# A change to a kernel

A Trainium2 kernel in raw Bass. Each change is traced through the code before it is run; then its result is given, and at the end why.

## The inputs

From the reference program:

~~~python
kernel_name = 'mk_gnn_preln_d2_gnn_r8_d3d61d'
~~~

The reference program's inputs, by name, type and shape:

~~~text
x: float32 [1250, 1024]
src: int32 [20000]
dst: int32 [20000]
edge_weight: float32 [20000]
L0_gnn_wenc: float32 [500, 1024]
L0_gnn_benc: float32 [500]
L0_gnn_wdec: float32 [1024, 500]
L0_gnn_bdec: float32 [1024]
L0_gnn_conv_weight: float32 [500, 500]
L0_gnn_lin_weight: float32 [500, 500]
L1_gnn_W: float32 [1024, 1024]
L1_gnn_b: float32 [1024]
~~~

## The kernel

This version passes the check below. Parts that the changes do not touch are left out, as marked.

~~~python
from contextlib import ExitStack
import concourse.bass as bass
from concourse import mybir
ALU = mybir.AluOpType
ACT = mybir.ActivationFunctionType
AX = mybir.AxisListType.X
F32 = mybir.dt.float32
F32R = mybir.dt.float32r
F16 = mybir.dt.float16
BF16 = mybir.dt.bfloat16
I32 = mybir.dt.int32
N = 1250
E = 20000
DIM = 1024
EMB = 500
PB = 125
NB = 10
FB = 4
KB = 8
NG = 5
GN = 250
NWIN = 250
WD = 5
WE = 128
STEP = 8
NSAMP = E // STEP
KEYS = WD * NB
GB = 2
BATCH = 4 * GB
HW = NWIN // 2 + 1
NBATCH = (NWIN + BATCH - 1) // BATCH
NU = NWIN // WD
EPS = 1e-5
GSCALE = 1024.0
MAGIC = 12582912.0
CH = E // PB
SCRATCH = 4096
NXN = 6
NHOT = 3
WARM = 60
BANKS = [(0, 0, 500), (1, 500, 1000), (2, 1000, 1250)]
SBUF0 = 4224
R1 = 5984
RA = R1 + 13120
A_SLOT = 10016
RC = RA + NG * A_SLOT
RH = RC + 25024
H_SLOT = 8000
RW = RH + NG * H_SLOT
RZ = RW + 32000
Z_SLOT = 16000
RN = RZ + 2 * Z_SLOT
RX = RN + 4064
RG = RW + NB * 4096
RB = RG + NB * 4096
REND = 225152
QUART = 8192
UNIT = 2016
RFREE = R1 + 7 * QUART
ORDER = (5, 2, 1, 6, 3, 4, 7)
TERMS = {5: ((0, 0, -1), (0, 1, 1)), 2: ((1, 0, 1), (1, 1, -1)), 1: ((0, 0, 1), (1, 1, 1)), 6: ((1, 1, 1),),
         3: ((0, 1, 1), (1, 1, 1)), 4: ((0, 0, 1), (1, 0, 1)), 7: ((0, 0, 1),)}
FINAL = ((3, 0, 1), (3, 1, 1), (4, 1, 0), (7, 0, 0))
class Signal:
    def __init__(self, sem, events, by=1):
        self.sem = sem
        self.by = by
        self.events = list(events)
        self.values = {e: (i + 1) * by for i, e in enumerate(self.events)}
        self.n = 0
    def at(self, *event):
        return self.sem, self.values[event]
    def up(self, *event):
        assert self.events[self.n] == event, (self.events[self.n], event)
        self.n += 1
        return self.sem, self.by
class Steps:
    def __init__(self, sem):
        self.sem = sem
        self.n = 0
    def up(self):
        self.n += 1
        return self.sem, 1
    def now(self):
        return self.sem, self.n
def f32(ap):
    return ap.bitcast(F32)
def build(nc, x, src, dst, ew, dst_s, sd_rows, w_rows, wenc, benc, conv, lin, wdec, W, b, out):
    ctx = ExitStack()
    def sem(name):
        return ctx.enter_context(nc.semaphore(name))
    def signal(name, events, by=1):
        return Signal(sem(name), events, by)
    def at(name, offset, shape, dt):
        return nc.alloc_sbuf_tensor_at(name, shape, dt, offset=SBUF0 + offset)
    small_at = [0]
    def small(name, shape, dt, width):
        n = width
        for s in shape[1:]:
            n *= s
        o = small_at[0]
        small_at[0] += -(-n // 32) * 32
        assert small_at[0] <= R1, small_at
        return at(name, o, shape, dt)
# ... lines 105 to 131 left out
    C = at("C", RC, [128, NB, N], F16)
# ... lines 133 to 165 left out
    h2lo = at("h2lo", RW + 20000, [128, NB, EMB], F32R)
    Ahi = [at(f"Ahi_{i}", RX + i * A_SLOT, [128, NB, GN], F32R) for i in range(2)]
    oulo = [at("oulo_0", R1, [128, FB, GN], F32R)] + hlo[:NG - 1]
    ouhi = [at("ouhi_0", R1 + 4000, [128, FB, GN], F32R)] + hhi[:NG - 1]
    wd32 = at("wd32", RA, [128, FB, DIM], F32)
    wdlo = at("wdlo", RA, [128, FB, DIM], F32R)
    wdhi = at("wdhi", RA + 2 * A_SLOT, [128, FB, DIM], F32R)
    x1 = at("x1", RW, [128, NB, DIM], F32)
    ghi = [at(f"ghi_{i}", RG + i * 4096, [128, DIM], F16) for i in range(NB)]
    glo = [at(f"glo_{i}", RG + i * 4096 + 2048, [128, DIM], F16) for i in range(NB)]
    bb = at("bb", RB, [128, DIM], F32)
    t32o = [RB + 4096, RB + 6144, R1 + 8192, R1 + 10240]
    t32 = [at(f"t32_{i}", t32o[i], [128, 512], F32) for i in range(4)]
    U32 = [at(f"U32_{u}", RH + u * H_SLOT, [128, KB, GN], F32) for u in range(NG)]
    Ulo = [at(f"Ulo_{u}", RH + u * H_SLOT, [128, KB, GN], F32R) for u in range(NG)]
    RQ = RFREE + 3 * UNIT
    raw_at = {"B11": R1, "B22": R1 + QUART, "B12": R1 + 2 * QUART, "B21": R1 + 3 * QUART, "S1": R1 + 4 * QUART,
              "S6": R1 + 5 * QUART, "S7": R1 + 6 * QUART}
    B32 = {name: at(f"{name}_32", o, [128, 4, 512], F32) for name, o in raw_at.items()}
    B_OF = {5: "B22", 2: "B11", 1: "S1", 6: "S6", 3: "B12", 4: "B21", 7: "S7"}
    Blo = {m: at(f"Blo_{m}", raw_at[B_OF[m]], [128, 4, 512], F32R) for m in ORDER}
    bhi_at = {5: RW, 2: RW + QUART, 1: RW + 2 * QUART, 6: RW + 3 * QUART, 3: RW + 4 * QUART, 4: RQ, 7: RQ + QUART}
    Bhi = {m: at(f"Bhi_{m}", bhi_at[m], [128, 4, 512], F32R) for m in ORDER}
    late = [RFREE + i * UNIT for i in range(3)] + [RQ + 2 * QUART + i * UNIT for i in range(4)]
    s_at = {5: RB, 2: RB + UNIT, 1: late[4], 6: late[5], 7: late[6]}
    S32 = {m: at(f"S32_{m}", o, [128, 4, PB], F32) for m, o in s_at.items()}
    Slo = {m: at(f"Slo_{m}", o, [128, 4, PB], F32R) for m, o in s_at.items()}
    Shi = [at(f"Shi_{i}", o, [128, 4, PB], F32R) for i, o in enumerate([RB + 2 * UNIT, RB + 3 * UNIT] + late[:4])]
    x1b = at("x1b", RG, [128, NB, DIM], F32)
    assert late[6] + UNIT <= RH and RB + 4 * UNIT <= REND
    gi_d = at("gi_d", RX, [128, N], F32)
    go_d = at("go_d", RX + 5024, [128, 4, N], BF16)
    go_s = at("go_s", RX + 15040, [128, 128], BF16)
    ge_f = at("ge_f", RX + 15296, [128, 5, CH], F32)
    gz = at("gz", RX + 18496, [128, 512], BF16)
    ge_i = at("ge_i", R1, [128, 2, CH], I32)
    ge_w = at("ge_w", R1 + 1280, [128, CH], F32)
    ge_b = at("ge_b", R1 + 1920, [128, CH], BF16)
    g_clo = at("g_clo", R1 + 2560, [128, NB, PB], F16)
    g_clt = at("g_clt", R1 + 5120, [128, NB, PB], F16)
    clt = [at(f"clt_{i}", RFREE + i * 2528, [128, NB, PB], F16) for i in range(2)]
    assert RFREE + 2 * 2528 <= RC
    ps_all = ctx.enter_context(nc.psum_tensor("ps", [128, 8, 512], F32))
    ps = [ps_all[:, i, :] for i in range(8)]
    rows_d = nc.dram_tensor("rows_scratch", (2, N), F32).ap()
    dinv_d = nc.dram_tensor("dinv_scratch", (1, N), F32).ap()
    x1_d = nc.dram_tensor("x1_scratch", (NB, PB, DIM), F32).ap()
    clo_d = nc.dram_tensor("clo_scratch", (NB, PB, NB * PB), F16).ap()
    SLOTS = [("enc", g, f) for g in range(NG) for f in range(FB)] + [("conv", k) for k in range(NB)]
    NE = NG * FB
    SPLIT = 4 * GN // WD // BATCH
    def hot_tile(i):
        return i % NHOT if i < SPLIT else (2, 0)[(i - SPLIT) % 2]
    def hot_before(i):
        same = [j for j in range(i) if hot_tile(j) == hot_tile(i)]
        return same[-1] if same else None
    hots = [[] for _ in SLOTS]
    for s in range(6, len(SLOTS) - 2):
        want = -(-NBATCH * (s - 5) // (len(SLOTS) - 8))
        hots[s] = list(range(sum(len(h) for h in hots), want))
    adjs = [[]] + hots[:-1]
    assert [i for h in hots for i in h] == list(range(NBATCH))
    turn_at = {2: 2, 3: 2, 4: 6, 5: 7, 6: 9, 7: 10, 8: 13, 9: 14}
    V_SUMS = (0, 1, 2, 4)
    def windows_of(i):
        return range(i * BATCH, min(NWIN, (i + 1) * BATCH))
    chunks = []
    for k in range(NB):
        js = list(range(k + 1, NB))
        chunks += [(k, js[i:i + 4]) for i in range(0, len(js), 4)]
    turns = {}
    for g in range(NG):
        for fo in range(FB):
            if (2, 2) <= (g, fo) <= (4, 1):
                turns[g, fo] = [chunks.pop(0) for _ in range(2) if chunks]
    assert not chunks
    SEQ = [("u", u, k) for u in range(NG) for k in range(KB)] + [("w", u, m) for u in range(NG) for m in ORDER]
    bank8 = {item: (2 + n) % 8 for n, item in enumerate(SEQ)}
    before8 = {item: SEQ[n - 8] if n >= 8 else None for n, item in enumerate(SEQ)}
    def turn_bank(k, h):
        return 5 - h if k in (1, 3) else 6 + h
    def agg_bank(g, fo):
        return (g * FB + fo) % 6
    def dec_bank(k, c):
        return (2 * k + c) % 6
    def one(n):
        return [(i,) for i in range(n)]
    GF = [(g, f) for g in range(NG) for f in range(FB)]
    KC = [(k, c) for k in range(NB) for c in range(2)]
# ... lines 255 to 266 left out
    d_B = {name: signal(f"d_{name}", [()], 16) for name in ("B22", "B11", "B12", "B21")}
    d_out = signal("d_out", [(u, half, c, i) for u in range(NG) for m, half, c in FINAL if (u, m) != (NG - 1, ORDER[-1])
                               for i in range(2)], 16)
    made_p = signal("made_p", [("identf0",), ("identf",), ("thr",), ("iota",)])
# ... lines 271 to 278 left out
    NORMS = [(0, 2), (2, 4), (4, 6), (6, 8), (8, 10)]
# ... lines 280 to 282 left out
    BH = [(k, h) for k in range(NB) for h in range(2)]
# ... lines 284 to 339 left out
    u_done = signal("u_done", [e[1:] for e in SEQ if e[0] == "u"])
    u_put = signal("u_put", [e[1:] for e in SEQ if e[0] == "u"])
    bias_ok = signal("bias_ok", one(NB))
    Bsum_ok = signal("Bsum_ok", [(m,) for m in (1, 6, 7, 3, 4)])
    Bhi_ok = signal("Bhi_ok", [(m,) for m in ORDER])
    Blo_ok = signal("Blo_ok", [(m,) for m in ORDER])
    W_SEQ = [e[1:] for e in SEQ if e[0] == "w"]
    S_ok = signal("S_ok", [(u, m) for u in range(NG) for m in (5, 2, 1, 6, 7)])
    Shi_ok = signal("Shi_ok", W_SEQ)
    Slo_ok = signal("Slo_ok", W_SEQ)
    w_done = signal("w_done", W_SEQ)
    term_ok = signal("term_ok", [(u, m, n) for u, m in W_SEQ for n in range(len(TERMS[m]))])
    LAST = W_SEQ[-1]
    half_done = signal("half_done", [()])
# ... lines 354 to 357 left out
    def last_term(u, m):
        return term_ok.at(u, m, len(TERMS[m]) - 1)
    g_made = signal("g_made", one(2))
    g_in = signal("g_in", one(3), 16)
    g_full, g_empty = sem("g_full"), sem("g_empty")
    g_sums = signal("g_sums", [(k, what) for k in range(NB) for what in ("sum", "turn0", "turn1")])
    g_take = signal("g_take", [(k, what) for k in range(NB) for what in ("lo", "turn0", "turn1")])
    g_put = signal("g_put", one(NB), 16)
    g_dq = signal("g_dq", [()])
    clt_in = [signal(f"clt_in{i}", [("v", k) for k in range(i, NB, 2)] + [("u", u) for u in range(NG)], 16)
              for i in range(2)]
    clt_used = signal("clt_used", [("v", k) for k in range(NB)] + [("u", u) for u in range(NG)])
    vs, As, gs = Steps(sem("vector_step")), Steps(sem("scalar_step")), Steps(sem("general_step"))
    def sync(q):
        def load_xn(k):
            q.dma_start(xn[k % NXN][:, :], x[k]).then_inc(*d_xn[k % NXN].up(k))
        def load_we(f):
            q.dma_start(we32[f][:, :, :], wenc[f]).then_inc(*d_we[f].up())
# ... lines 376 to 396 left out
        with q.If(general > 0):
            q.wait_ge(*win_done.at(NWIN - 1))
            q.wait_ge(*conv_done.at(NB - 1))
            q.wait_ge(*edge_ok.at())
            for i, (dest, s_ap) in enumerate(((ge_i[0:PB, 0, :], src), (ge_i[0:PB, 1, :], dst), (ge_w[0:PB, :], ew))):
                q.dma_start(dest, s_ap.rearrange("(p c) -> p c", c=CH)).then_inc(*g_in.up(i))
            for k in range(NB):
                q.wait_ge(*g_take.at(k, "turn1"))
                q.dma_start(clo_d[k], g_clt[0:PB].rearrange("p a c -> p (a c)")).then_inc(*g_put.up(k))
            q.wait_ge(*g_put.at(NB - 1))
        q.wait_ge(*dinv_ok.at())
# ... lines 408 to 414 left out
        q.dma_start(wd32[:, :, :], wdec).then_inc(*d_wd.up())
        q.wait_ge(*agg_done.at(NG - 1, FB - 1))
        for k in range(NB):
            q.dma_start(x1[:, k, :], x[k]).then_inc(*d_x1[k].up("x"))
        q.dma_start(bb[0:PB, :], b.to_broadcast([PB, DIM])).then_inc(*d_bb.up())
        def load_clt(i, *event):
            q.dma_start(clt[i][0:PB].rearrange("p a c -> p (a c)"), clo_d[event[-1] * 2 + i if event[0] == "u" else event[-1]]
                        ).then_inc(*clt_in[i].up(*event))
        with q.If(general > 0):
            for k in range(NB):
                if k >= 2:
                    q.wait_ge(*clt_used.at("v", k - 2))
                load_clt(k % 2, "v", k)
        q.wait_ge(*dec_done.at(NB - 1, 1))
        q.wait_ge(*glo_p.at(NB - 2, 1))
# ... lines 430 to 432 left out
        for k in range(NB):
            q.wait_ge(*bias_ok.at(k))
            q.dma_start(x1_d[k], x1[0:PB, k, :]).then_inc(*d_x1[k].up("away"))
        with q.If(general > 0):
            for u in range(NG):
                for i in range(2):
                    q.wait_ge(*(clt_used.at("u", u - 1) if u else clt_used.at("v", NB - 1)))
                    load_clt(i, "u", u)
        q.wait_ge(*u_done.at(NG - 1, KB - 1))
        for k in range(NB):
            q.wait_ge(*d_x1[k].at("away"))
            q.dma_start(x1b[0:PB, k, :], x1_d[k]).then_inc(*d_x1[k].up("biased"))
        for u in range(NG):
            for m, half, c in FINAL:
                k, cs = 2 * u + half, slice(512 * c, 512 * c + 512)
                if (u, m) == LAST:
                    break
                q.wait_ge(*term_ok.at(u, m, [t[:2] for t in TERMS[m]].index((half, c))))
                for i, (r0, r1) in enumerate(((0, 120), (120, PB))):
                    q.dma_start(out[k * PB + r0:k * PB + r1, cs], x1b[r0:r1, k, cs]).then_inc(*d_out.up(u, half, c, i))
        k = 2 * (NG - 1)
# ... lines 454 to 461 left out
    def gpsimd(p):
# ... lines 463 to 473 left out
        def gather(t):
            p.wait_ge(*row_ok.at(t))
            where = bass.IndirectOffsetOnAxis(ap=row_i[0:HW, t:t + 1], axis=0)
            p.indirect_dma_start(sdw[0:HW, t].rearrange("p a e -> p (a e)"), None, sd_rows, where
                                 ).then_inc(*d_gat[2 * t].up())
            p.indirect_dma_start(ww[0:HW, t, :], None, w_rows, where).then_inc(*d_gat[2 * t + 1].up())
# ... lines 480 to 501 left out
        for k in range(NB - 1):
            for c in range(2):
                p.wait_ge(*t32_ok.at(k, c))
                cs = slice(512 * c, 512 * c + 512)
                p.tensor_tensor(glo[k][0:PB, cs], t32[(2 * k + c) % 4][0:PB, :], ghi[k][0:PB, cs], ALU.subtract
                                ).then_inc(*glo_p.up(k, c))
        def quarter(u, i, j):
            return U32[u][:, 4 * j:4 * j + 4, i * PB:i * PB + PB]
        def row_sum(u, m):
            one_of, other, op = {5: ((0, 0), (0, 1), ALU.add), 2: ((1, 0), (1, 1), ALU.add), 1: ((0, 0), (1, 1), ALU.add),
                                 6: ((1, 0), (0, 0), ALU.subtract), 7: ((0, 1), (1, 1), ALU.subtract)}[m]
            if u:
                p.wait_ge(*w_done.at(u - 1, m))
            p.tensor_tensor(S32[m][:, :, :], quarter(u, *one_of), quarter(u, *other), op).then_inc(*S_ok.up(u, m))
        def row_lo(u, m):
            i = {3: 0, 4: 1}.get(m)
            of = S32[m][:, :, :] if i is None else quarter(u, i, i)
            o_ap = Slo[m][:, :, :] if i is None else Ulo[u][:, 4 * i:4 * i + 4, i * PB:i * PB + PB]
            p.wait_ge(*Shi_ok.at(u, m))
            p.tensor_tensor(o_ap, of, f32(Shi[W_SEQ.index((u, m)) % 6][:, :, :]), ALU.subtract).then_inc(*Slo_ok.up(u, m))
        p.wait_ge(*Blo_ok.at(3))
        p.wait_ge(*bias_ok.at(NB - 1))
        for u in range(NG):
            p.wait_ge(*u_put.at(u, KB - 1))
            row_sum(u, 5)
            row_sum(u, 2)
            row_lo(u, 5)
            if u == 0:
                row_lo(u, 2)
                p.wait_ge(*u_done.at(NG - 1, KB - 1))
                row_sum(u, 1)
                row_sum(u, 6)
            else:
                row_sum(u, 1)
                row_lo(u, 2)
                row_sum(u, 6)
# ... lines 538 to 541 left out
    def scalar(a):
        a.wait_ge(*made_v.at("ones"))
        a.activation(col["sq"][:, 0:1], onesf[:, 0:1], ACT.Sigmoid)
        def count_samples(i):
            if i == 0:
                a.wait_ge(*spread.at())
                a.wait_ge(*made_v.at("thr_half"))
            else:
                a.wait_ge(*counted.at(0))
            a.activation(junk[0:HW], ps_all[0:HW, 0:5, 0:500], ACT.Sign, scale=-1.0, bias=thr_half[0:HW, i:i + 1],
                         accum_out=cnt[0:HW, i:i + 1]).then_inc(*counted.up(i))
        def block_mean(k):
            a.wait_ge(*d_xn[k % NXN].at(k))
            a.activation(wide[0:PB, 0], xn[k % NXN][0:PB, :], ACT.Copy, scale=1.0 / DIM,
                         accum_out=mv[0:PB, k, 0:1]).then_inc(*sums_ok.up(k, "mean"))
        def block_var(k):
            a.wait_ge(*sums_ok.at(k, "mean"))
            a.activation(wide[0:PB, 1], xn[k % NXN][0:PB, :], ACT.Square, scale=-1.0, bias=mv[0:PB, k, 0:1],
                         accum_out=mv[0:PB, k, 1:2]).then_inc(*sums_ok.up(k, "var"))
        def wenc_hi(f):
            a.wait_ge(*d_we[f].at())
            a.activation(wehi[f][:, :, :], we32[f][:, :, :], ACT.Copy).then_inc(*whi_a.up(f))
        def z_relu(k, h):
            kw = dict(scale=col["rstd"][0:PB, k:k + 1], bias=col["nb"][0:PB, k:k + 1])
            part = xn[k % NXN][0:PB, 512 * h:512 * h + 512]
            a.wait_ge(*norm_ok.at(norm_of[k]))
            a.activation(part, part, ACT.Relu, **kw).then_inc(*relu_a.up(k, h))
        def z_hi(k, h):
            g, i = divmod(k, 2)
            a.wait_ge(*z_turned.at(k, h))
            if g >= 2:
                a.wait_ge(*enc_done.at(g - 2, FB - 1))
            a.activation(zhi[g % 2][:, 4 * h:4 * h + 4, i * PB:i * PB + PB],
                         ps[turn_bank(k, h)][:, 0:4 * PB].rearrange("p (k n) -> p k n", n=PB), ACT.Relu
                         ).then_inc(*zhi_ok.up(k, h))
        def enc_sigmoid(s):
            g, f = SLOTS[s][1:]
            a.wait_ge(*enc_done.at(g, f))
            if s == 0:
                a.wait_ge(*d_be.at())
            a.activation(h32[g][0:PB, f, :], ps[s % 3][0:PB, 0:GN], ACT.Sigmoid, bias=benc_t[0:PB, f:f + 1])
            if f == 0 and g < NG - 1:
                a.wait_ge(*one_row.at(g))
            a.activation(hhi[g][0:PB, f, :], ps[s % 3][0:PB, 0:GN], ACT.Sigmoid, bias=benc_t[0:PB, f:f + 1]
                         ).then_inc(*hhi_ok.up(g, f))
        def adj_evac(u):
            bank = 3 + u % 3
            v = ps[bank][0:PB, 0:500].rearrange("p (w x l a) -> p x a w l", w=WD, x=2, l=WD, a=NB)
            g, d0 = divmod(u * 25, GN)
            a.wait_ge(*win_done.at(u * WD + WD - 1))
            a.activation(C[0:PB, :, u * 25:u * 25 + 25].rearrange("p a (w l) -> p a w l", w=WD), v[:, 0], ACT.Copy)
            a.activation(A32[g][0:PB, :, d0:d0 + 25].rearrange("p a (w l) -> p a w l", w=WD), v[:, 1], ACT.Copy
                         ).then_inc(*A_put.up(u))
        def conv_evac_hi(k):
            a.wait_ge(*conv_done.at(k))
            a.activation(h2hi[0:PB, k, :], ps[(NE + k) % 3][0:PB, 0:EMB], ACT.Copy).then_inc(*h2hi_ok.up(k))
        count_samples(0)
        count_samples(1)
# ... lines 600 to 608 left out
        for s, slot in enumerate(SLOTS):
# ... lines 610 to 651 left out
            if s in (17, 18):
                js = slice(2 * s - 34, 2 * s - 32)
                a.wait_ge(*d_cv.at())
                a.activation(cvhi[:, js, :], cv32[:, js, :], ACT.Copy).then_inc(*cvhi_ok.up(s - 17))
            if s == 19:
                a.wait_ge(*d_lin.at())
                a.activation(lnhi[:, :, :], ln32[:, :, :], ACT.Copy).then_inc(*lnhi_ok.up())
            if slot[0] == "conv":
                conv_evac_hi(slot[1])
        def split_A(g, s0):
            if (g, s0) == (0, 0):
                a.wait_ge(*A_put.at(NU - 1))
                a.wait_ge(*settled.at())
                a.wait_ge(*conv_done.at(NB - 1))
            if g >= 2:
                a.wait_ge(*agg_done.at(g - 2, FB - 1))
            a.activation(Ahi[g % 2][0:PB, s0:s0 + 5, :], A32[g][0:PB, s0:s0 + 5, :], ACT.Copy).then_inc(*ahi_ok.up(g, s0))
        def agg_evac(g, fo):
            if (g, fo) == (0, 0):
                a.wait_ge(*one_row0.at())
            a.wait_ge(*agg_done.at(g, fo))
            a.activation(ouhi[g][0:PB, fo, :], ps[agg_bank(g, fo)][0:PB, 0:GN], ACT.Copy).then_inc(*ouhi_ok.up(g, fo))
        def degree(k):
            a.wait_ge(*diagC.at(k))
            if k >= 2:
                a.wait_ge(*deg_a.at(k - 2))
            a.activation(vjunk[0:PB, :], C[0:PB, k, :], ACT.Copy, accum_out=col["deg"][0:PB, k:k + 1]
                         ).then_inc(*deg_a.up(k))
        def turn_put(g, fo, n, k, js):
            bank = 6 + n
            put = ps[bank][0:PB, :].bitcast(F16).rearrange("p (j c) -> p j c", c=128)[:, :, 0:PB]
            m, j0, j1 = len(js), js[0], js[-1] + 1
            a.wait_ge(*turned.at(g, fo, n))
            a.activation(C[0:PB, j0:j1, k * PB:(k + 1) * PB], put[:, 0:m], ACT.Copy)
            a.activation(C[0:PB, k, j0 * PB:j1 * PB].rearrange("p (j c) -> p j c", j=m), put[:, m:2 * m], ACT.Copy
                         ).then_inc(*ct_ok.up(g, fo, n))
        split_A(0, 0)
        split_A(0, 5)
        for g in range(NG):
            for fo in range(FB):
# ... lines 692 to 697 left out
                if g == NG - 1:
                    if fo == 0:
                        a.wait_ge(*d_wd.at())
                    a.activation(wdhi[:, fo, :], wd32[:, fo, :], ACT.Copy).then_inc(*wdhi_ok.up(fo))
                for n, (k, js) in enumerate(turns.get((g, fo), ())):
                    turn_put(g, fo, n, k, js)
# ... lines 704 to 706 left out
        for half in range(2):
            a.wait_ge(*turned.at("d", half))
            for i in range(5):
                k = 5 * half + i
                ins = a.activation(C[0:PB, k, k * PB:(k + 1) * PB],
                                   ps[6 + half][0:PB, :].bitcast(F16)[:, i * 128:i * 128 + PB], ACT.Copy)
            ins.then_inc(*ct_ok.up("d", half))
        def norm2_root(k):
            a.wait_ge(*ve_ok.at(k))
            a.activation(col["sq"][0:PB, k:k + 1], col["ve"][0:PB, k:k + 1], ACT.Sqrt).then_inc(*sqk_ok.up(k))
        def norm2_apply(k):
            kw = dict(scale=col["sc2"][0:PB, k:k + 1], bias=col["nb2"][0:PB, k:k + 1])
            a.wait_ge(*nb2_ok.at(k))
            a.activation(ghi[k][0:PB, :], x1[0:PB, k, :], ACT.Relu, **kw).then_inc(*ghi_ok.up(k))
            for c in range(2):
                if k >= 2:
                    a.wait_ge(*glo_p.at(k - 2, c))
                a.activation(t32[(2 * k + c) % 4][0:PB, :], x1[0:PB, k, 512 * c:512 * c + 512], ACT.Relu, **kw
                             ).then_inc(*t32_ok.up(k, c))
        for k in range(NB):
            norm2_root(k)
            if k > 0:
                norm2_apply(k - 1)
        norm2_apply(NB - 1)
        def u_evac(u):
            for k in range(KB):
                a.wait_ge(*u_done.at(u, k))
                a.activation(U32[u][:, k, :], ps[bank8["u", u, k]][:, 0:GN], ACT.Copy).then_inc(*u_put.up(u, k))
        def W_hi(m):
            if m in (2, 5):
                a.wait_ge(*d_B[B_OF[m]].at())
            else:
                a.wait_ge(*Bsum_ok.at(m))
            if ORDER.index(m) < 5:
                for k in range(2 * ORDER.index(m), 2 * ORDER.index(m) + 2):
                    a.wait_ge(*d_x1[k].at("away"))
            a.activation(Bhi[m][:, :, :], B32[B_OF[m]][:, :, :], ACT.Copy).then_inc(*Bhi_ok.up(m))
        def row_hi(u, m):
            n = W_SEQ.index((u, m))
            if n >= 6:
                a.wait_ge(*w_done.at(*W_SEQ[n - 6]))
            if m in (3, 4):
                i = m - 3
                a.wait_ge(*u_put.at(u, KB - 1))
                of = U32[u][:, 4 * i:4 * i + 4, i * PB:i * PB + PB]
            else:
                a.wait_ge(*S_ok.at(u, m))
                of = S32[m][:, :, :]
            a.activation(Shi[n % 6][:, :, :], of, ACT.Copy).then_inc(*Shi_ok.up(u, m))
        for u in range(NG):
            u_evac(u)
            if u == 1:
                for m in (5, 2, 1):
                    W_hi(m)
            if u == 2:
                W_hi(6)
                W_hi(3)
            if u == 3:
                row_hi(0, 5)
                row_hi(0, 2)
        row_hi(0, 1)
        W_hi(4)
        row_hi(0, 6)
        W_hi(7)
        for n, (u, m) in enumerate(W_SEQ):
            if n >= 4:
                row_hi(u, m)
        k = 2 * (NG - 1)
        for i in range(2):
# ... lines 776 to 778 left out
    def vector(v):
# ... lines 780 to 789 left out
        def norm_stats(k):
            t = xn[k % NXN]
            v.wait_ge(*d_xn[k % NXN].at(k))
            v.bn_stats(stats[0:PB, k, 0, :], t[0:PB, 0:512])
            v.bn_stats(stats[0:PB, k, 1, :], t[0:PB, 512:1024]).then_inc(*x_seen.up(k))
            v.wait_ge(*x_seen.at(k))
            v.bn_aggr(mv[0:PB, k, :], stats[0:PB, k].rearrange("p a s -> p (a s)")).then_inc(*agg_ok.up(k))
        def find_windows(t):
            v.wait_ge(*counted.at(t))
            v.tensor_scalar(cnt[0:HW, t:t + 1], cnt[0:HW, t:t + 1], 0.5, NSAMP / 2 - 1.0, ALU.mult, ALU.add).then_inc(*vs.up())
            v.wait_ge(*vs.now())
            v.tensor_scalar(row_i[0:HW, t:t + 1], cnt[0:HW, t:t + 1], 0.0, None, ALU.max).then_inc(*row_ok.up(t))
        def with_eps(c0, c1, scale=1.0):
            return v.tensor_scalar(col["ve"][0:PB, c0:c1], mv[0:PB, c0:c1, 1], scale, EPS, ALU.mult, ALU.add)
# ... lines 804 to 829 left out
        def z_lo(k):
            g, i = divmod(k, 2)
            for h in range(2):
                o_ap = zlo[g % 2][:, 4 * h:4 * h + 4, i * PB:i * PB + PB]
                v.wait_ge(*zhi_ok.at(k, h))
                v.scalar_tensor_tensor(o_ap, ps[turn_bank(k, h)][:, 0:4 * PB].rearrange("p (k n) -> p k n", n=PB), 0.0,
                                       f32(zhi[g % 2][:, 4 * h:4 * h + 4, i * PB:i * PB + PB]), ALU.max, ALU.subtract
                                       ).then_inc(*zlo_ok.up(k, h))
        def wenc_lo(f):
            v.wait_ge(*(whi_a if f else whi_p).at(f))
            v.tensor_tensor(welo[f][:, :, :], we32[f][:, :, :], f32(wehi[f][:, :, :]), ALU.subtract).then_inc(*wlo_ok.up(f))
        def enc_lo(s):
            g, f = SLOTS[s][1:]
            v.wait_ge(*hhi_ok.at(g, f))
            v.tensor_tensor(hlo[g][0:PB, f, :], h32[g][0:PB, f, :], f32(hhi[g][0:PB, f, :]), ALU.subtract
                            ).then_inc(*hlo_ok.up(g, f))
# ... lines 846 to 854 left out
            def along(kind, width):
                return edge_k[:, kind, ws[0]:ws[-1] + 1].rearrange("p (q g) -> p q g", q=nq).unsqueeze(2).to_broadcast(
                    [128, nq, width, GB])
# ... lines 858 to 866 left out
        def conv_evac_lo(k):
            v.wait_ge(*h2hi_ok.at(k))
            v.tensor_tensor(h2lo[0:PB, k, :], ps[(NE + k) % 3][0:PB, 0:EMB], f32(h2hi[0:PB, k, :]), ALU.subtract
                            ).then_inc(*h2lo_ok.up(k))
        def edge_keys():
            src_i = sdw[0:HW, :, 0, :]
            K = [k[0:HW] for k in kf]
# ... lines 874 to 895 left out
        def edge_weights():
            K = [k[0:HW] for k in kf]
# ... lines 898 to 963 left out
        def last_lo():
            conv_evac_lo(NB - 2)
            conv_evac_lo(NB - 1)
# ... lines 967 to 1030 left out
        def split_A(g, s0):
            v.wait_ge(*ahi_ok.at(g, s0))
            v.tensor_tensor(Alo[g][0:PB, s0:s0 + 5, :], A32[g][0:PB, s0:s0 + 5, :], f32(Ahi[g % 2][0:PB, s0:s0 + 5, :]),
                            ALU.subtract).then_inc(*alo_ok.up(g, s0))
        def agg_evac(g, fo):
            v.wait_ge(*ouhi_ok.at(g, fo))
            v.tensor_tensor(oulo[g][0:PB, fo, :], ps[agg_bank(g, fo)][0:PB, 0:GN], f32(ouhi[g][0:PB, fo, :]), ALU.subtract
                            ).then_inc(*oulo_ok.up(g, fo))
# ... lines 1039 to 1078 left out
        with v.If(general > 0):
# ... lines 1080 to 1082 left out
            for j in range(3):
# ... lines 1084 to 1089 left out
                else:
                    ins.then_inc(*g_dq.up())
            v.wait_ge(*clt_used.at("v", NB - 1))
            v.tensor_reduce(col["dr"][0:PB, :], ps[7][0:PB, 0:30].rearrange("p (k j) -> p k j", j=3), AX, ALU.add
                            ).then_inc(*gs.up())
# ... lines 1095 to 1102 left out
        def residual(k, c):
            r = x1[0:PB, k, 512 * c:512 * c + 512]
            v.wait_ge(*d_x1[k].at("x"))
            v.wait_ge(*dec_done.at(k, c))
            v.tensor_tensor(r, r, ps[dec_bank(k, c)][0:PB, 0:512], ALU.add).then_inc(*x1_ok.up(k, c))
        def norm2_stats(k, c):
            v.wait_ge(*x1_ok.at(k, c))
            return v.bn_stats(stats[0:PB, k, c, :], x1[0:PB, k, 512 * c:512 * c + 512])
        def norm2_step(k, n):
            ks = slice(k, k + 1)
            y, t, t2, var, r, s2 = (col[name][0:PB, ks] for name in ("ry", "rt", "rt2", "ve", "rstd", "sc2"))
            if n == 0:
                v.wait_ge(*sqk_ok.at(k))
                v.reciprocal(y, col["sq"][0:PB, ks]).then_inc(*vs.up())
            else:
                v.wait_ge(*step_done[0])
# ... lines 1119 to 1126 left out
            if n == 5:
                v.tensor_scalar(s2, r, col["dinv"][0:PB, ks], GSCALE, ALU.mult, ALU.mult).then_inc(*vs.up())
            if n == 6:
                v.scalar_tensor_tensor(col["nb2"][0:PB, ks], mv[0:PB, k, 0:1], -1.0, s2, ALU.mult, ALU.mult
# ... lines 1131 to 1169 left out
        def W_sum(m, o, one_of, other, op):
            v.tensor_tensor(B32[o][:, :, :], B32[one_of][:, :, :], B32[other][:, :, :], op).then_inc(*Bsum_ok.up(m))
        def W_lo(m):
            v.wait_ge(*Bhi_ok.at(m))
            v.tensor_tensor(Blo[m][:, :, :], B32[B_OF[m]][:, :, :], f32(Bhi[m][:, :, :]), ALU.subtract
                            ).then_inc(*Blo_ok.up(m))
# ... lines 1176 to 1210 left out
    def tensor(t):
        def mm(o_ap, lhsT, rhs, start, stop):
            return t.matmul(o_ap, lhsT, rhs, start=start, stop=stop)
        def mm_loaded(o_ap, lhsT, rhs, stop):
            return t.add_instruction(mybir.InstMatmult(
                name=nc.get_next_instruction_name(), engine=mybir.EngineType.PE,
                ins=[t.lower_ap(rhs), t.lower_ap(lhsT, for_matmul_weights=True)], outs=[t.lower_ap(o_ap)],
                start_tensor_calc=False, stop_tensor_calc=stop, tile_size=(128, 128), tile_position=(0, 0), ldweights=False))
# ... lines 1219 to 1232 left out
        def share(n, of, ws):
            return ws[len(ws) * n // of:len(ws) * (n + 1) // of]
        def slot_bank(s):
            if s >= 3:
                b4 = SLOTS[s - 3]
                t.wait_ge(*(hhi_ok.at(*b4[1:]) if b4[0] == "enc" else h2lo_ok.at(b4[1])))
            return ps[s % 3]
# ... lines 1240 to 1244 left out
            def one_pass(k, kind, start, stop):
                if kind == "lw" and g == 0 and k == 0:
                    t.wait_ge(*wlo_ok.at(f))
                if kind == "hh" and f == 0 and k % 4 == 0:
                    t.wait_ge(*zhi_ok.at(2 * g + 1, k // 4))
                if kind == "lz" and f == 0 and k % 4 == 0:
                    t.wait_ge(*zlo_ok.at(2 * g + 1, k // 4))
                return mm(o_ap, (welo if kind == "lw" else wehi)[f][:, k, :], (zlo if kind == "lz" else zhi)[i][:, k, :],
                          start, stop)
# ... lines 1254 to 1265 left out
        def first_hi(f):
            o_ap = slot_bank(f)[0:PB, 0:GN]
            t.wait_ge(*(whi_a if f else whi_p).at(f))
            for k in range(KB):
                mm(o_ap, wehi[f][:, k, :], zhi[0][:, k, :], k == 0, False)
                mm(o_ap, wehi[f][:, k, :], zlo[0][:, k, :], False, False)
        def first_lo(f):
            t.wait_ge(*wlo_ok.at(f))
            for k in range(KB):
                ins = mm(ps[f % 3][0:PB, 0:GN], welo[f][:, k, :], zhi[0][:, k, :], False, k == KB - 1)
            ins.then_inc(*enc_done.up(0, f))
        def conv_block(s, ws):
# ... lines 1278 to 1283 left out
            for j in range(FB):
                L, H = hlo[g][0:PB, j, n0:n0 + PB], hhi[g][0:PB, j, n0:n0 + PB]
# ... lines 1286 to 1381 left out
        def agg_lin(g, fo):
# ... lines 1383 to 1392 left out
            for j in range(FB):
                H, L = hhi[g][0:PB, j, :], hlo[g][0:PB, j, :]
# ... lines 1395 to 1399 left out
        def agg_edges(g, fo):
            o_ap, fs = ps[agg_bank(g, fo)][0:PB, 0:GN], slice(fo * PB, fo * PB + PB)
            for k in range(NB):
                hi, lo = h2hi[0:PB, k, fs], h2lo[0:PB, k, fs]
                if k % 5 == 0 and fo == 0:
                    t.wait_ge(*ahi_ok.at(g, k))
                mm(o_ap, hi, Ahi[g % 2][0:PB, k, :], False, False)
                if k % 5 == 0 and fo == 0:
                    t.wait_ge(*alo_ok.at(g, k))
                mm(o_ap, hi, Alo[g][0:PB, k, :], False, False)
                ins = mm(o_ap, lo, Ahi[g % 2][0:PB, k, :], False, k == NB - 1)
            ins.then_inc(*agg_done.up(g, fo))
        def bank_of_turn(event, n):
            same = [e for e in turn_keys[:turn_keys.index(event)] if e[-1] == n]
            if same:
                t.wait_ge(*ct_ok.at(*same[-1]))
            return ps[6 + n][0:PB, :].bitcast(F16)
# ... lines 1417 to 1438 left out
        def degrees_extra():
            t.wait_ge(*g_dq.at())
            for k in range(NB):
                i = k % 2
                t.wait_ge(*clt_in[i].at("v", k))
                for d in range(NB):
                    ins = mm(ps[7][0:PB, 3 * k:3 * k + 3], clt[i][0:PB, d, :], dq[0:PB, d, :], d == 0, d == NB - 1)
                ins.then_inc(*clt_used.up("v", k))
        def decode():
            for k in range(NB):
                for c in range(2):
# ... lines 1450 to 1454 left out
                    for j in range(FB):
                        K = PB + 1 if j == 0 else PB
                        H, L = ouhi[g][0:K, j, ns], oulo[g][0:PB, j, ns]
# ... lines 1458 to 1466 left out
                    ins.then_inc(*dec_done.up(k, c))
        def bank_of(item):
            b4, bank = before8[item], bank8[item]
            if b4 is None:
                t.wait_ge(*(ct_ok.at("d", bank - 6) if bank >= 6 else x1_ok.at(*KC[18 + bank if bank < 2 else 12 + bank])))
            else:
                t.wait_ge(*(u_put.at(*b4[1:]) if b4[0] == "u" else last_term(*b4[1:])))
            return ps[bank]
        def u_mm(k, bank, u, d):
            o_ap, ct = bank[:, 0:GN], C[0:PB, d, u * GN:(u + 1) * GN]
            ks = slice(k * 128, (k + 1) * 128)
            if u == 0:
                t.wait_ge(*ghi_ok.at(d))
            mm(o_ap, ghi[d][0:PB, ks], ct, d == 0, False)
            if u == 0:
                t.wait_ge(*(glo_p.at(d, 1) if d < NB - 1 else glo_v.at(d, 1)))
            return mm(o_ap, glo[d][0:PB, ks], ct, False, d == NB - 1)
        def u_extra(u, ks, banks):
            for i in range(2):
                t.wait_ge(*clt_in[i].at("u", u))
            for k in ks:
                for i in range(2):
                    for d in range(NB):
                        for part in (ghi, glo):
                            ins = mm(banks[k][:, i * PB:(i + 1) * PB], part[d][0:PB, k * 128:(k + 1) * 128], clt[i][0:PB, d, :],
                                     False, False)
            if ks[-1] == KB - 1:
                ins.then_inc(*clt_used.up("u", u))
        def u_group(u, extra):
            if u == 0:
                for ks in (range(0, 6), range(6, 8)):
                    banks = {k: bank_of(("u", u, k)) for k in ks}
                    for d in range(NB - 1):
                        for k in ks:
                            u_mm(k, banks[k], u, d)
                    if extra:
                        u_extra(u, ks, banks)
                    for k in ks:
                        u_mm(k, banks[k], u, NB - 1).then_inc(*u_done.up(u, k))
                return
            for k in range(KB):
                bank = bank_of(("u", u, k))
                for d in range(NB - 1):
                    u_mm(k, bank, u, d)
                if extra:
                    u_extra(u, [k], {k: bank})
                u_mm(k, bank, u, NB - 1).then_inc(*u_done.up(u, k))
        def w_product(u, m):
            o_ap = bank_of(("w", u, m))[0:PB, 0:512]
            H = Shi[W_SEQ.index((u, m)) % 6]
            i = {3: 0, 4: 1}.get(m)
            L = Slo[m] if i is None else Ulo[u][:, 4 * i:4 * i + 4, i * PB:i * PB + PB]
            t.wait_ge(*Shi_ok.at(u, m))
            if u == 0:
                t.wait_ge(*Bhi_ok.at(m))
            for j in range(4):
                mm(o_ap, H[:, j, :], Bhi[m][:, j, :], j == 0, False)
            if u == 0:
                t.wait_ge(*Blo_ok.at(m))
            for j in range(4):
                mm(o_ap, H[:, j, :], Blo[m][:, j, :], False, False)
            t.wait_ge(*Slo_ok.at(u, m))
            for j in range(4):
                ins = mm(o_ap, L[:, j, :], Bhi[m][:, j, :], False, j == 3)
            ins.then_inc(*w_done.up(u, m))
        def last_product(u, m):
            H, L = Shi[W_SEQ.index((u, m)) % 6], Slo[m]
            n = len(SEQ) - 1
            banks = [bank_of(("w", u, m)), ps[(bank8["w", u, m] + 1) % 8]]
            t.wait_ge(*last_term(*SEQ[n - 7][1:]))
            t.wait_ge(*Shi_ok.at(u, m))
            t.wait_ge(*Slo_ok.at(u, m))
            for i, done in enumerate((half_done, w_done)):
                cs, bank = slice(256 * i, 256 * i + 256), banks[i]
                for j in range(4):
                    mm(bank[0:PB, cs], H[:, j, :], Bhi[m][:, j, cs], j == 0, False)
                    mm(bank[0:PB, cs], H[:, j, :], Blo[m][:, j, cs], False, False)
                    ins = mm(bank[0:PB, cs], L[:, j, :], Bhi[m][:, j, cs], False, j == 3)
                ins.then_inc(*(done.up() if i == 0 else done.up(u, m)))
        def u_and_w(extra):
            for u in range(NG):
                u_group(u, extra)
            for u, m in W_SEQ[:-1]:
                w_product(u, m)
            last_product(*LAST)
        def second_half(extra):
            aggregate()
            if extra:
                degrees_extra()
            decode()
            t.wait_ge(*ct_ok.at("d", 1))
            u_and_w(extra)
        with t.If(general == 0):
            second_half(False)
        for done in (agg_done, turned, dec_done, u_done, w_done, half_done):
            done.n = 0
        with t.Else():
# ... lines 1564 to 1567 left out
        def _(eng):
            sync(eng)
        @block.gpsimd
        def _(eng):
            gpsimd(eng)
        @block.scalar
        def _(eng):
            scalar(eng)
        @block.vector
        def _(eng):
            vector(eng)
        @block.tensor
        def _(eng):
            tensor(eng)
    ctx.close()
_INS = ("x", "src", "dst", "ew", "dst_s", "sd_rows", "w_rows", "wenc", "benc", "conv", "lin", "wdec", "W", "b")
# ... lines 1584 to 1589 left out
    def pad_rows(a, axis):
        width = [(0, 0)] * a.ndim
        width[axis] = (0, 128 - a.shape[axis])
        return np.pad(a, width)
    def windows(a, fill):
        a = np.pad(a, (0, WE), constant_values=fill)
        return a[np.arange(0, E, STEP)[:, None] + np.arange(WE)]
# ... lines 1597 to 1614 left out
def kernel(**inputs):
# ... lines 1616 to 1620 left out
    for name, a in _layout(**inputs).items():
        arrays[f"in_{name}_dram"] = a
        args.append(nc.dram_tensor(f"in_{name}_dram", a.shape, _mybir.dt.from_np(a.dtype), kind="ExternalInput").ap())
    out = nc.dram_tensor("out_0_dram", (N, DIM), F32, kind="ExternalOutput").ap()
# ... lines 1625 to 1628 left out
~~~

## The check

Each version is built for the chip and then run in the instruction-level simulator with its race detector on. The run must end, and the outputs must be finite and agree with the reference within bounds. A version can fail by a data race, a semaphore race, a deadlock, NaN or inf, wrong values, a read of memory that it has not written, or a refusal by the build. The simulator fills memory that was never written with NaN and refuses most reads of bytes that still belong to an earlier tile. The race detector takes semaphore waits and drains, with what follows from them, as order. Queue order serves between TensorE's matmuls and transposes, except in the row-tile case below; on another engine it does not order a compute instruction's write after an earlier compute instruction's read, whatever the distance. It also counts as data races, when nothing orders them, two engines on one PSUM bank and 32-partition quadrant, reads included; two matmuls from different row tiles of one tiling mode into one bank and quadrant; and two Pool instructions in which different Q7 cores both read or both write the same 16 partitions, the cores being counted from each operand's start partition. A wait on an engine's compute instruction covers its earlier compute instructions. Most reads of SBUF or PSUM bytes last written under another tensor's name are refused, padding included.

## Change 1, to the kernel above

~~~diff
--- before.py
+++ after.py
@@ -176,8 +176,9 @@
     bb = at("bb", RB, [128, DIM], F32)
     t32o = [RB + 4096, RB + 6144, R1 + 8192, R1 + 10240]
     t32 = [at(f"t32_{i}", t32o[i], [128, 512], F32) for i in range(4)]
-    U32 = [at(f"U32_{u}", RH + u * H_SLOT, [128, KB, GN], F32) for u in range(NG)]
-    Ulo = [at(f"Ulo_{u}", RH + u * H_SLOT, [128, KB, GN], F32R) for u in range(NG)]
+    U_all = at("U_all", RH, [128, NG, KB, GN], F32)
+    U_lo = at("U_lo", RH, [128, NG, KB, GN], F32R)
+    U32, Ulo = ([a[:, u] for u in range(NG)] for a in (U_all, U_lo))
     RQ = RFREE + 3 * UNIT
     raw_at = {"B11": R1, "B22": R1 + QUART, "B12": R1 + 2 * QUART, "B21": R1 + 3 * QUART, "S1": R1 + 4 * QUART,
               "S6": R1 + 5 * QUART, "S7": R1 + 6 * QUART}
@@ -203,7 +204,8 @@
     ge_b = at("ge_b", R1 + 1920, [128, CH], BF16)
     g_clo = at("g_clo", R1 + 2560, [128, NB, PB], F16)
     g_clt = at("g_clt", R1 + 5120, [128, NB, PB], F16)
-    clt = [at(f"clt_{i}", RFREE + i * 2528, [128, NB, PB], F16) for i in range(2)]
+    clt = [at(f"clt_{i}", o, [128, NB, PB], F16) for i, o in enumerate(
+        (RFREE, RFREE + 2528, RH + 4 * H_SLOT, RH + 4 * H_SLOT + 2528))]
     assert RFREE + 2 * 2528 <= RC
     ps_all = ctx.enter_context(nc.psum_tensor("ps", [128, 8, 512], F32))
     ps = [ps_all[:, i, :] for i in range(8)]
@@ -239,7 +241,8 @@
             if (2, 2) <= (g, fo) <= (4, 1):
                 turns[g, fo] = [chunks.pop(0) for _ in range(2) if chunks]
     assert not chunks
-    SEQ = [("u", u, k) for u in range(NG) for k in range(KB)] + [("w", u, m) for u in range(NG) for m in ORDER]
+    PAIRS = ((0, 1), (2, 3), (4,))
+    SEQ = [("u", p, k) for p in range(len(PAIRS)) for k in range(KB)] + [("w", u, m) for u in range(NG) for m in ORDER]
     bank8 = {item: (2 + n) % 8 for n, item in enumerate(SEQ)}
     before8 = {item: SEQ[n - 8] if n >= 8 else None for n, item in enumerate(SEQ)}
     def turn_bank(k, h):
@@ -364,8 +367,8 @@
     g_take = signal("g_take", [(k, what) for k in range(NB) for what in ("lo", "turn0", "turn1")])
     g_put = signal("g_put", one(NB), 16)
     g_dq = signal("g_dq", [()])
-    clt_in = [signal(f"clt_in{i}", [("v", k) for k in range(i, NB, 2)] + [("u", u) for u in range(NG)], 16)
-              for i in range(2)]
+    clt_in = [signal(f"clt_in{i}", ([("v", k) for k in range(i, NB, 2)] if i < 2 else []) +
+                     [("u", p[i // 2]) for p in PAIRS if i // 2 < len(p)], 16) for i in range(4)]
     clt_used = signal("clt_used", [("v", k) for k in range(NB)] + [("u", u) for u in range(NG)])
     vs, As, gs = Steps(sem("vector_step")), Steps(sem("scalar_step")), Steps(sem("general_step"))
     def sync(q):
@@ -418,7 +421,7 @@
             q.dma_start(x1[:, k, :], x[k]).then_inc(*d_x1[k].up("x"))
         q.dma_start(bb[0:PB, :], b.to_broadcast([PB, DIM])).then_inc(*d_bb.up())
         def load_clt(i, *event):
-            q.dma_start(clt[i][0:PB].rearrange("p a c -> p (a c)"), clo_d[event[-1] * 2 + i if event[0] == "u" else event[-1]]
+            q.dma_start(clt[i][0:PB].rearrange("p a c -> p (a c)"), clo_d[event[-1] * 2 + i % 2 if event[0] == "u" else event[-1]]
                         ).then_inc(*clt_in[i].up(*event))
         with q.If(general > 0):
             for k in range(NB):
@@ -436,9 +439,9 @@
         with q.If(general > 0):
             for u in range(NG):
                 for i in range(2):
-                    q.wait_ge(*(clt_used.at("u", u - 1) if u else clt_used.at("v", NB - 1)))
-                    load_clt(i, "u", u)
-        q.wait_ge(*u_done.at(NG - 1, KB - 1))
+                    q.wait_ge(*(clt_used.at("u", u // 2 * 2 - 1) if u > 1 else clt_used.at("v", NB - 1)))
+                    load_clt(2 * (u % 2) + i, "u", u)
+        q.wait_ge(*u_done.at(len(PAIRS) - 1, KB - 1))
         for k in range(NB):
             q.wait_ge(*d_x1[k].at("away"))
             q.dma_start(x1b[0:PB, k, :], x1_d[k]).then_inc(*d_x1[k].up("biased"))
@@ -522,13 +525,13 @@
         p.wait_ge(*Blo_ok.at(3))
         p.wait_ge(*bias_ok.at(NB - 1))
         for u in range(NG):
-            p.wait_ge(*u_put.at(u, KB - 1))
+            p.wait_ge(*u_put.at(u // 2, KB - 1))
             row_sum(u, 5)
             row_sum(u, 2)
             row_lo(u, 5)
             if u == 0:
                 row_lo(u, 2)
-                p.wait_ge(*u_done.at(NG - 1, KB - 1))
+                p.wait_ge(*u_done.at(len(PAIRS) - 1, KB - 1))
                 row_sum(u, 1)
                 row_sum(u, 6)
             else:
@@ -728,10 +731,12 @@
             if k > 0:
                 norm2_apply(k - 1)
         norm2_apply(NB - 1)
-        def u_evac(u):
-            for k in range(KB):
-                a.wait_ge(*u_done.at(u, k))
-                a.activation(U32[u][:, k, :], ps[bank8["u", u, k]][:, 0:GN], ACT.Copy).then_inc(*u_put.up(u, k))
+        def u_evac(p, k):
+            us = PAIRS[p]
+            a.wait_ge(*u_done.at(p, k))
+            a.activation(U_all[:, us[0]:us[-1] + 1, k, :],
+                         ps[bank8["u", p, k]][:, 0:len(us) * GN].rearrange("p (g n) -> p g n", n=GN), ACT.Copy
+                         ).then_inc(*u_put.up(p, k))
         def W_hi(m):
             if m in (2, 5):
                 a.wait_ge(*d_B[B_OF[m]].at())
@@ -747,23 +752,24 @@
                 a.wait_ge(*w_done.at(*W_SEQ[n - 6]))
             if m in (3, 4):
                 i = m - 3
-                a.wait_ge(*u_put.at(u, KB - 1))
+                a.wait_ge(*u_put.at(u // 2, KB - 1))
                 of = U32[u][:, 4 * i:4 * i + 4, i * PB:i * PB + PB]
             else:
                 a.wait_ge(*S_ok.at(u, m))
                 of = S32[m][:, :, :]
             a.activation(Shi[n % 6][:, :, :], of, ACT.Copy).then_inc(*Shi_ok.up(u, m))
-        for u in range(NG):
-            u_evac(u)
-            if u == 1:
-                for m in (5, 2, 1):
-                    W_hi(m)
-            if u == 2:
-                W_hi(6)
-                W_hi(3)
-            if u == 3:
-                row_hi(0, 5)
-                row_hi(0, 2)
+        for p in range(len(PAIRS)):
+            for k in range(KB):
+                u_evac(p, k)
+                if (p, k) == (0, KB - 1):
+                    for m in (5, 2, 1):
+                        W_hi(m)
+                if (p, k) == (1, 3):
+                    W_hi(6)
+                    W_hi(3)
+                if (p, k) == (1, KB - 1):
+                    row_hi(0, 5)
+                    row_hi(0, 2)
         row_hi(0, 1)
         W_hi(4)
         row_hi(0, 6)
@@ -1472,45 +1478,47 @@
             else:
                 t.wait_ge(*(u_put.at(*b4[1:]) if b4[0] == "u" else last_term(*b4[1:])))
             return ps[bank]
-        def u_mm(k, bank, u, d):
-            o_ap, ct = bank[:, 0:GN], C[0:PB, d, u * GN:(u + 1) * GN]
+        def u_mm(k, bank, p, d):
+            us = PAIRS[p]
+            o_ap, ct = bank[:, 0:len(us) * GN], C[0:PB, d, us[0] * GN:(us[-1] + 1) * GN]
             ks = slice(k * 128, (k + 1) * 128)
-            if u == 0:
+            if p == 0:
                 t.wait_ge(*ghi_ok.at(d))
             mm(o_ap, ghi[d][0:PB, ks], ct, d == 0, False)
-            if u == 0:
+            if p == 0:
                 t.wait_ge(*(glo_p.at(d, 1) if d < NB - 1 else glo_v.at(d, 1)))
             return mm(o_ap, glo[d][0:PB, ks], ct, False, d == NB - 1)
-        def u_extra(u, ks, banks):
-            for i in range(2):
-                t.wait_ge(*clt_in[i].at("u", u))
-            for k in ks:
+        def u_extra(p, ks, banks):
+            for n, u in enumerate(PAIRS[p]):
                 for i in range(2):
-                    for d in range(NB):
-                        for part in (ghi, glo):
-                            ins = mm(banks[k][:, i * PB:(i + 1) * PB], part[d][0:PB, k * 128:(k + 1) * 128], clt[i][0:PB, d, :],
-                                     False, False)
-            if ks[-1] == KB - 1:
-                ins.then_inc(*clt_used.up("u", u))
-        def u_group(u, extra):
-            if u == 0:
+                    t.wait_ge(*clt_in[2 * n + i].at("u", u))
+                for k in ks:
+                    for i in range(2):
+                        for d in range(NB):
+                            for part in (ghi, glo):
+                                ins = mm(banks[k][:, n * GN + i * PB:n * GN + (i + 1) * PB],
+                                         part[d][0:PB, k * 128:(k + 1) * 128], clt[2 * n + i][0:PB, d, :], False, False)
+                if ks[-1] == KB - 1:
+                    ins.then_inc(*clt_used.up("u", u))
+        def u_group(p, extra):
+            if p == 0:
                 for ks in (range(0, 6), range(6, 8)):
-                    banks = {k: bank_of(("u", u, k)) for k in ks}
+                    banks = {k: bank_of(("u", p, k)) for k in ks}
                     for d in range(NB - 1):
                         for k in ks:
-                            u_mm(k, banks[k], u, d)
+                            u_mm(k, banks[k], p, d)
                     if extra:
-                        u_extra(u, ks, banks)
+                        u_extra(p, ks, banks)
                     for k in ks:
-                        u_mm(k, banks[k], u, NB - 1).then_inc(*u_done.up(u, k))
+                        u_mm(k, banks[k], p, NB - 1).then_inc(*u_done.up(p, k))
                 return
             for k in range(KB):
-                bank = bank_of(("u", u, k))
+                bank = bank_of(("u", p, k))
                 for d in range(NB - 1):
-                    u_mm(k, bank, u, d)
+                    u_mm(k, bank, p, d)
                 if extra:
-                    u_extra(u, [k], {k: bank})
-                u_mm(k, bank, u, NB - 1).then_inc(*u_done.up(u, k))
+                    u_extra(p, [k], {k: bank})
+                u_mm(k, bank, p, NB - 1).then_inc(*u_done.up(p, k))
         def w_product(u, m):
             o_ap = bank_of(("w", u, m))[0:PB, 0:512]
             H = Shi[W_SEQ.index((u, m)) % 6]
@@ -1544,8 +1552,8 @@
                     ins = mm(bank[0:PB, cs], L[:, j, :], Bhi[m][:, j, cs], False, j == 3)
                 ins.then_inc(*(done.up() if i == 0 else done.up(u, m)))
         def u_and_w(extra):
-            for u in range(NG):
-                u_group(u, extra)
+            for p in range(len(PAIRS)):
+                u_group(p, extra)
             for u, m in W_SEQ[:-1]:
                 w_product(u, m)
             last_product(*LAST)
~~~

### Trace

1. Diff, hunk by hunk.
 - `U32`/`Ulo`: ten tensors become `U_all` and `U_lo` at RH, `[128, NG, KB, GN]`, sliced by u.
 - `clt`: two F16 buffers become four; 2 and 3 lie at `RH + 4 * H_SLOT` and 2528 above.
 - `SEQ`: the "u" items are now (pair, k) over `PAIRS`, 24 instead of 40; `bank8` and `before8` follow, and so do the events of `u_done` and `u_put`.
 - `clt_in`: four signals, with "u" events split by position in the pair.
 - sync: `load_clt` index `i % 2`, new waits on `clt_used`, the final `u_done` index.
 - gpsimd: `u_put` and `u_done` indices.
 - scalar: `u_evac(p, k)` copies up to 500 columns; `W_hi` and `row_hi` are interleaved differently.
 - tensor: `u_mm`, `u_extra`, `u_group`, `u_and_w` work per pair.

2. Addresses. RA = 19104, RC = 69184, RH = 94208, RW = 134208. One u slice is 8·250·4 = 8000 bytes = `H_SLOT`, so `U_all` covers 94208 to 134208 and ends exactly at RW. Each `U32[u]` keeps its old bytes. `a[:, u]` is an access pattern of shape [128, 8, 250], and the later subscripts are of the form already applied to `ps`. The new clt buffers occupy 126208 to 128708 and 128736 to 131236, inside slot 4. Total footprint does not grow.

3. Do clt 2 and 3 collide with former tenants of slot 4? `oulo` and `ouhi` for g ≥ 1 take `hlo[:NG - 1]` and `hhi[:NG - 1]`, so slot 4 is not visibly a decode operand. The h declarations are left out. The sync queue has passed `agg_done.at(NG - 1, FB - 1)` and `dec_done.at(NB - 1, 1)` before these loads. PE reads of h tensors precede those increments, and PE's `hhi_ok` and other waits order the producers. On the printed lines, earlier use closes with `q.wait_ge(*dec_done.at(NB - 1, 1))`.

4. Do they collide with the later tenant, U4? The slot is written by `u_evac(2, k)` behind `a.wait_ge(*u_done.at(p, k))`. clt 2 and 3 are read only for u = 1 (pair 0) and u = 3 (pair 1). PE issues both pairs wholly before pair 2, and the Trainium skill states that matmuls start and complete in program order. So `u_done(2, 0)` covers the last clt 3 read. No later load targets clt 2 or 3: u = 4 uses `2 * (4 % 2) + i` = 0, 1. Closed.

5. Clt signals by hand. `clt_in[0]` has v0, v2, v4, v6, v8, u0, u2, u4; `clt_in[1]` has v1 to v9 by twos, then u0, u2, u4; `clt_in[2]` and `[3]` have u1, u3. Sync issues u0 to 0,1; u1 to 2,3; u2 to 0,1; u3 to 2,3; u4 to 0,1, matching each event list, so the assertion in `up` holds. Waits: u0 and u1 on `("v", 9)`; u2 and u3 on `u // 2 * 2 - 1` = 1; u4 on 3. Those cover the last reads of the replaced buffers. Each semaphore gets its next increment only after PE waited on the previous value and then raised `clt_used`, so no two DMAs share one in flight. DRAM block: u1 gives `clo_d[2]` and `clo_d[3]`; u3 gives 6 and 7. Correct.

6. `u_extra`. For pair 0 it runs with ks 0–5 and 6–7; `ks[-1] == KB - 1` holds only on the second, and raises u0 then u1. Pair 1 raises u2, u3 at k = 7; pair 2 raises u4. That is the `clt_used` order. Columns are 0–125, 125–250, 250–375, 375–500, within the 500 the d = 0 matmul started. Its bits are set there, so `start=False` adds. The reset tuple omits `clt_used`, but only the extra branch raises it.

7. Banks. The u output is 500 fp32 = 2000 bytes, within one 2 KiB bank, and 500 moving columns are within 512. Pair 0 takes banks 2 to 7, 0, 1, the same first waits as before. Pair 1's predecessor is ("u", 0, k), pair 2's is ("u", 1, k), the first eight w products' is ("u", 2, k). 24 and 40 are both 0 mod 8, so every w product keeps its bank. The last n goes from 74 to 58, and (2 + 58) % 8 = 4 as before. Each reuse waits on `u_put` or the last term, so evacuation and PE writes of one bank are ordered.

8. `u_evac`. Pair 0, k = 0 writes `U_all[:, 0:2, 0, :]`, shape [128, 2, 250], from bank columns 0:500 seen as (2, 250). Pair 2 writes [128, 1, 250] from 250. Column n·250 + c is C column u·250 + c, because `ct` runs from us[0]·250 to (us[-1]+1)·250. Values land in the right u. ScalarE reading PSUM and writing fp32 SBUF is legal; the partition dimension is dim 0. Earlier ouhi/oulo in slots 0 to 3 were read by decode, ahead of `u_done(0, 0)` on PE.

9. Could the scalar order deadlock? It is evac pair 0, W_hi(5, 2, 1), evac pair 1 k 0–3, W_hi(6, 3), evac k 4–7, row_hi(0,5), row_hi(0,2), evac pair 2. W_hi needs `d_B`, `Bsum_ok` and the away copies for blocks 0–9; sync issues those copies before its clt loop. The order of the W_hi calls is unchanged, so the vector's partner sequence, partly left out, meets the same order. row_hi(0,5) needs `S_ok(0,5)`: Pool waits `Blo_ok(3)`, `bias_ok(9)` and `u_put(0, 7)`, none dependent on pair 2. Pool then does row_lo 5 and 2 and waits `u_done(2, 7)`; PE pair 2 needs only `u_put(1, k)` and clt, both available. row_hi(0,1) comes after all evacuations. No cycle.

10. Is anything reused too early? C is overwritten by Bhi[4], S32[1] and others, gated by Pool's wait on `u_done(len(PAIRS) - 1, KB - 1)`, which Bhi[4] gets through `S_ok(0, 1)`; that event is the last read of C, ghi, glo and clt. `x1b` over ghi waits the same event. Shi 2 to 5 over clt 0 and 1 starts at row_hi(0,1), also behind it. All close.

11. U data for later rows. Pool waits `u_put(u // 2, 7)`: u = 1 pair 0, u = 3 pair 1, u = 4 pair 2. row_hi for m = 3, 4 uses the same. Is a U32 quarter read under the wrong name after `Ulo` overwrites it? The written quarters remain per u, and that row order is unchanged; its tail (lines 538–541) is left out, so nothing is assumed about it. The wider evac never rewrites a slot after row_lo on it, because Pool waits on k = 7 of that pair first.

12. A leftover `u_put`/`u_done` index of the old form, such as (4, 7), would stop the build, and every printed use is converted. Left-out vector lines cannot be checked. The riskiest new access is the clt 2/3 load into slot 4, closed against U4 by `a.wait_ge(*u_done.at(p, k))` and against earlier tenants by `dec_done`. No fault was found, so the forecast is a pass.

Verdict before the run: it passes the check (chance of passing: 87 in 100).

### Result

The version passed the check. It also gave the right result on a Trainium2 chip.

## Why change 1 passed

A near version read memory that it had not written, or went out of bounds:

~~~text
RuntimeError: Attempt to read data for sbuf tensor U32_0_195 (id: 152) accessed memory that's potentially conflicting with
  - U_all_194 (line 95, 
~~~

From that version to this one:

~~~diff
--- before.py
+++ after.py
@@ -178,6 +178,6 @@
     t32 = [at(f"t32_{i}", t32o[i], [128, 512], F32) for i in range(4)]
     U_all = at("U_all", RH, [128, NG, KB, GN], F32)
-    U32 = [at(f"U32_{u}", RH + u * H_SLOT, [128, KB, GN], F32) for u in range(NG)]
-    Ulo = [at(f"Ulo_{u}", RH + u * H_SLOT, [128, KB, GN], F32R) for u in range(NG)]
+    U_lo = at("U_lo", RH, [128, NG, KB, GN], F32R)
+    U32, Ulo = ([a[:, u] for u in range(NG)] for a in (U_all, U_lo))
     RQ = RFREE + 3 * UNIT
     raw_at = {"B11": R1, "B22": R1 + QUART, "B12": R1 + 2 * QUART, "B21": R1 + 3 * QUART, "S1": R1 + 4 * QUART,
~~~

The easiest place to break was the naming of the U bytes. `u_evac` now writes both rows of a pair at once, through `U_all[:, us[0]:us[-1] + 1, k, :]`, while Pool's `quarter` and ScalarE's `row_hi` read through `U32[u]`. The line that keeps this right is `U32, Ulo = ([a[:, u] for u in range(NG)] for a in (U_all, U_lo))`: `U32[u]` is a view of `U_all`, so writer and reader share one tensor.

In the near version `U32` was still five separate tensors at `RH + u * H_SLOT`, over the same bytes. Its message names `U32_0_195` as the tensor read and `U_all_194` as the conflicting one. The rule is the stated check that most reads of bytes last written under another tensor's name are refused; the message shows it applied. The reading instruction is not named; likely it is Pool's first `row_sum`.

The other new overlay, clt 2 and 3 inside slot 4 of U, holds because those buffers are read only for u = 1 and u = 3, in pairs 0 and 1. ScalarE writes slot 4 only after `a.wait_ge(*u_done.at(p, k))` for pair 2, and matmuls complete in program order, as the Trainium skill states.

The trace in hindsight. Step 2 decided it, by taking `a[:, u]` as a view that keeps each row's bytes; it did not spell out the name rule that the near version broke. Step 11 raised names, for the `Ulo` overwrite only.

Step 10 is right that C is overwritten by Bhi[4] and S32[1]: C spans 69184 to 94184, `Bhi[4]` starts at RQ = 5984 + 57344 + 6048 = 69376, and `S32[1]` is at `late[4]` = 69376 + 16384 + 2016 = 87776, both inside C. Its clause "Shi 2 to 5 over clt 0 and 1" is too wide: `RFREE` = 63328, the clt pair ends at 68356, and only Shi 2, 3 and 4 start below that. Shi 5 is at `late[3]` = 69376 + 16384 = 85760, inside C. The order that the step claims still holds, because the first write of Shi 5 comes after `row_hi(0, 1)` on ScalarE, which waits for `S_ok(0, 1)`.

To carry over. When one write is widened over several raw-address SBUF buffers, check that every later reader of bytes last written by it goes through a view of the tensor that was written: most reads of them through another tensor placed on the same bytes are refused.
